# A change to a kernel

A Trainium2 kernel in raw Bass. Each change is traced through the code before it is run; then its result is given, and at the end why.

## The inputs

The reference program's inputs, by name, type and shape:

~~~text
x: float32 [6250, 256]
src: int32 [206250]
dst: int32 [206250]
edge_weight: float32 [206250]
L0_gnn_weight: float32 [256, 256]
L0_gnn_bias: float32 [256]
L0_mix_w_qkv: float32 [1536, 256]
L0_mix_w_out: float32 [256, 512]
L0_mix_b_out: float32 [256]
L0_ffn_router_w: float32 [8, 256]
L0_ffn_w1: float32 [8, 256, 256]
L0_ffn_b1: float32 [8, 256]
L0_ffn_w2: float32 [8, 256, 256]
L0_ffn_b2: float32 [8, 256]
~~~

## The kernel

This version passes the check below. Parts that the changes do not touch are left out, as marked.

~~~python
import concourse.bass as bass
from concourse import mybir
from contextlib import ExitStack
F32 = mybir.dt.float32
F32R = mybir.dt.float32r
I32 = mybir.dt.int32
ALU = mybir.AluOpType
ACT = mybir.ActivationFunctionType
AX = mybir.AxisListType
P = 128
N = 6250
D = 256
KD = D // P
TILES = -(-N // P)
FULL = N // P
LAST = N - FULL * P
NPAD = TILES * P
EDGES = 206250
EPT = 8
QT = 4
GE = EPT * P
GROUPS = -(-EDGES // GE)
REPEATED = GROUPS * GE - EDGES
COLS = GROUPS * EPT
QUADS = COLS // QT
SUMS = QT
ROWS = TILES * P + P
HEADS, DH = 8, 64
INNER = HEADS * DH
PAIRS = HEADS // 2
EXPERTS = 8
EPS = 1e-5
GB = GROUPS // 2
CH = 250
CHUNKS = N // CH
CT = 7
SLOTS = 4
class Chain:
    def __init__(self, eng, sem, base=0):
        self.eng, self.sem, self.base, self.n = eng, sem, base, 0
    def __call__(self, ins):
        self.n += 1
        ins.then_inc(self.sem, 1)
        self.eng.wait_ge(self.sem, self.base + self.n)
def over_tiles(eng, count, unroll, body):
    rounds = count // unroll
    with eng.Fori(0, rounds) as i:
        for u in range(unroll):
            body(i * unroll + u, u)
    for t in range(rounds * unroll, count):
        body(t, t % unroll)
def build(nc, x, src, dst, ew, src_rows, w_gnn, b_gnn, w_kvT, w_q, w_outT, b_out,
          w_routerT, w12, b1T, b2, out):
    ctx = ExitStack()
    with ctx:
        def sb(name, shape, dt=F32):
            return ctx.enter_context(nc.sbuf_tensor(name, shape, dt))
        def ps(name, shape):
            return ctx.enter_context(nc.psum_tensor(name, shape, F32))
        def sem(name):
            return ctx.enter_context(nc.semaphore(name))
        feat_rows = nc.dram_tensor("feat_rows", (ROWS, D), F32).ap()
        edge_sums = [nc.dram_tensor(f"edge_sums{r}", (ROWS, D), F32).ap() for r in range(SUMS)]
        acc = sb("acc", [P, TILES, D])
        xnT = sb("xnT", [P, KD, NPAD])
        wr = sb("wr", [P, KD, EXPERTS])
        b1_sb = sb("b1_sb", [P, EXPERTS, KD])
        b2_sb = sb("b2_sb", [EXPERTS, D])
        ident = sb("ident", [P, P])
        eps = sb("eps", [P, 1])
        first = ctx.enter_context(ExitStack())
        def early(name, shape, dt=F32):
            return first.enter_context(nc.sbuf_tensor(name, shape, dt))
        stats = early("stats", [P, 2 * CHUNKS, 6])
        ln = early("ln", [P, 6, TILES])
        edge_area = early("edge_area", [P, 3 * COLS + 4 * QT * D])
        src_tab = edge_area[:, 0:COLS]
# ... lines 78 to 99 left out
        brow = early("brow", [1, 3, D])
        ring = early("ring", [P, 2, KD, P])
        sq = early("sq", [P, 2, HEADS, DH])
        k_sb = early("k_sb", [P, INNER])
# ... lines 104 to 121 left out
        LOADS = 10
# ... lines 123 to 131 left out
        XC = 12
        with nc.Block() as block:
            @block.sync
            def _(sp):
                for c in range(FULL // XC):
                    sp.dma_start(acc[:, c * XC:(c + 1) * XC, :],
                                 x[c * XC * P:(c + 1) * XC * P, :].rearrange("(t p) d -> p t d", p=P)).then_inc(s_x[c], 16)
                sp.wait_ge(s_pad, 1)
                sp.dma_start(acc[0:LAST, FULL, :], x[FULL * P:N, :]).then_inc(s_x[4], 16)
                sp.dma_start(raw[0], dst).then_inc(s_dst, 16)
                sp.dma_start(raw[1], src).then_inc(s_dst, 16)
                n = 0
                for to, of in ((wkv[:, :, :], w_kvT.rearrange("(k p) e -> p k e", p=P)),
                               (ew_tab, ew),
                               (wg[:, :, :], w_gnn.rearrange("(k p) e -> p k e", p=P)),
                               (wq[:, :, :], w_q.rearrange("(k p) e -> p k e", p=P)),
                               (woT[:, :, :], w_outT.rearrange("(k p) e -> p k e", p=P)),
                               (wr[:, :, :], w_routerT.rearrange("(k p) e -> p k e", p=P)),
                               (b1_sb[:, :, :], b1T),
                               (b2_sb[:, :], b2),
                               (brow[:, 0, :], b_gnn), (brow[:, 1, :], b_out)):
                    sp.dma_start(to, of).then_inc(s_w, 16)
                    n += 16
                assert n == 16 * LOADS
                sp.wait_ge(s_pad, 2)
                for to in edge_sums[:SUMS // 2]:
                    sp.dma_start(to.rearrange("(t p) d -> p t d", p=P),
                                 zeros[:, :].unsqueeze(1).to_broadcast([P, ROWS // P, D])).then_inc(s_zero, 16)
                sp.dma_start(feat_rows[NPAD:ROWS, :], zeros[:, :]).then_inc(s_zero, 16)
                sp.wait_ge(s_w, n)
                sp.wait_ge(s_dst, 32)
            @block.gpsimd
            def _(pool):
                link = Chain(pool, s_pch)
                link(nc.gpsimd.memset(ident[:, :], 0.0))
                nc.gpsimd.affine_select(out=ident[:, :], in_=ident[:, :], compare_op=ALU.not_equal, fill=1.0, base=0,
                                        pattern=[[-1, P]], channel_multiplier=1).then_inc(s_const, 1)
                nc.gpsimd.iota(iota[:, :], pattern=[[1, P]], base=0, channel_multiplier=0,
                               allow_small_or_imprecise_dtypes=True).then_inc(s_const, 1)
                link(nc.gpsimd.memset(earlier[:, :], 1.0))
                nc.gpsimd.affine_select(out=earlier[:, :], in_=earlier[:, :], compare_op=ALU.is_gt, fill=0.0, base=0,
                                        pattern=[[-1, P]], channel_multiplier=1).then_inc(s_const, 1)
                nc.gpsimd.iota(spare[:, :], pattern=[[0, 1]], base=N, channel_multiplier=1,
                               allow_small_or_imprecise_dtypes=True).then_inc(s_const, 1)
                pool.wait_ge(s_dst, 32)
                nc.gpsimd.tensor_copy(src_tab, raw[1])
                nc.gpsimd.tensor_copy(dst_tab, raw[0]).then_inc(s_tabs, 1)
                pool.wait_ge(s_w, 16 * LOADS)
                tail = ew_tab[:, COLS - EPT:COLS]
                nc.gpsimd.affine_select(out=tail, in_=tail, compare_op=ALU.is_ge, fill=0.0, base=-REPEATED,
                                        pattern=[[P, EPT]], channel_multiplier=1).then_inc(s_const, 1)
                heads = wkv[:, :, :].rearrange("p k (h c) -> p (k h) c", c=DH)
                half = sq[:, :, :, :].rearrange("p a h c -> p (a h c)").rearrange("p (g c) -> p g c", c=DH // 2)
                n = DH // 2
                link(nc.gpsimd.tensor_tensor(half, heads[:, :, 0:n], heads[:, :, n:], ALU.add))
                while n > 1:
                    n //= 2
                    link(nc.gpsimd.tensor_tensor(half[:, :, 0:n], half[:, :, 0:n], half[:, :, n:2 * n], ALU.add))
                link(nc.gpsimd.tensor_scalar_mul(half[:, :, 0], half[:, :, 0], 1.0 / DH))
                link(nc.gpsimd.tensor_tensor(heads, heads, half[:, :, 0:1].to_broadcast([P, 4 * HEADS, DH]), ALU.subtract))
                link(nc.gpsimd.tensor_tensor(brow[:, 2, :], brow[:, 0, :], brow[:, 1, :], ALU.add))
            @block.vector
            def _(dve):
                nc.vector.memset(acc[:, FULL, :], 0.0).then_inc(s_pad, 1)
                link = Chain(dve, s_ch)
                nc.vector.memset(eps[:, :], EPS)
# ... lines 198 to 209 left out
                base = link.n
                def row(t, slot):
                    dve.wait_ge(s_turn, t + 1)
                    nc.vector.tensor_scalar(work[:, slot, :], acc[:, bass.ds(t, 1), :], ln[:, 0, bass.ds(t, 1)],
                                            ln[:, 1, bass.ds(t, 1)], ALU.subtract, ALU.mult).then_inc(s_row, 1)
                def chunk(c, kept):
                    dve.wait_ge(s_kept, kept)
                    dve.sem_inc(s_passed, 1)
                    for k in range(KD):
                        last = nc.vector.bn_stats(stats[:, bass.ds(c + k * CHUNKS, 1), :].rearrange("p c s -> p (c s)"),
                                                  xnT[:, k, bass.ds(c * CH, CH)])
                    return last
# ... lines 222 to 243 left out
            def _(act):
                act.wait_ge(s_var, 1)
                nc.scalar.activation(ln[:, 2, :], ln[:, 1, :], ACT.Sqrt, bias=eps[:, :]).then_inc(s_std, 1)
                def keep(t, slot):
                    act.wait_ge(s_turn, t + 3)
                    to = xnT[:, :, bass.ds(t * P, P)]
                    nc.scalar.copy(to, bank[slot][:, 0:D].rearrange("p (k n) -> p k n", k=KD)).then_inc(s_kept, 1)
                act.sem_inc(s_kept, 2)
                over_tiles(act, TILES, 2, keep)
                act.wait_ge(s_var, 2)
                for k in range(KD):
                    nc.scalar.activation(fm[:, k, 3:4], fm[:, k, 1:2], ACT.Sqrt, scale=N / (N - 1.0)).then_inc(s_std, 1)
            @block.tensor
            def _(pe):
                pe.wait_ge(s_const, 1)
                pe.sem_inc(s_turn, 2)
                def turn(t, slot):
                    pe.wait_ge(s_row, t + 1)
                    pe.wait_ge(s_kept, t + 1)
                    for k in range(KD):
                        last = nc.tensor.transpose(bank[slot][:, k * P:(k + 1) * P], work[:, slot, k * P:(k + 1) * P], ident[:, :])
                    last.then_inc(s_turn, 1)
                over_tiles(pe, TILES, 2, turn)
# ... lines 267 to 269 left out
        FS = 8
# ... lines 271 to 277 left out
        with nc.Block() as block:
            @block.vector
            def _(dve):
                def operand(t, slot):
                    dve.wait_ge(b_done, t + 1)
                    for k in range(KD):
                        last = nc.vector.tensor_scalar(ring[:, slot, k, :], xnT[:, k, bass.ds(t * P, P)], fm[:, k, 0:1],
                                                       fm[:, k, 3:4], ALU.subtract, ALU.mult)
                    last.then_inc(b_ready, 1)
                over_tiles(dve, TILES, 2, operand)
                link = Chain(dve, b_ch)
                dve.wait_ge(b_bt, 1)
                for b in range(2):
                    for m, op in ((0, ALU.min), (1, ALU.max)):
                        link(nc.vector.tensor_reduce(bcol[:, b, m:m + 1], bank[2 + b][0:GB, m * P:(m + 1) * P], AX.X, op))
                link(nc.vector.tensor_tensor(bcol_i[:, :, :], bcol[:, :, 1:2], bcol[:, :, 0:1], ALU.subtract))
                link(nc.vector.tensor_single_scalar(bcol_i[:, :, :], bcol_i[:, :, :], 7, ALU.arith_shift_right))
                nc.vector.tensor_copy(bcol[:, :, 1:2], bcol_i[:, :, :]).then_inc(b_bc, 1)
                dve.wait_ge(b_br, 1)
                nc.vector.tensor_copy(table[:, 0:GROUPS], bank[4][0:1, 0:GROUPS])
                nc.vector.tensor_reduce(table[:, GROUPS:], bank[4][0:1, 256:256 + GROUPS], AX.X, ALU.max)
                by_group = dst_tab.rearrange("p (g j) -> p g j", j=EPT)
                link(nc.vector.tensor_tensor(by_group, by_group, bank[6][:, 0:GROUPS].unsqueeze(2).to_broadcast([P, GROUPS, EPT]),
                                             ALU.subtract))
            @block.tensor
            def _(pe):
                pe.sem_inc(b_done, 2)
                def product(t, slot):
                    pe.wait_ge(b_ready, t + 1)
                    pe.wait_ge(b_copied, t + 1)
                    for k in range(KD):
                        last = nc.tensor.matmul(bank[slot][:, 0:D], ring[:, slot, k, :], wg[:, k, :], start=k == 0, stop=k == KD - 1)
                    last.then_inc(b_done, 1)
                over_tiles(pe, TILES, 2, product)
                for b in range(2):
                    for m in range(2):
                        last = nc.tensor.transpose(bank[2 + b][0:GB, m * P:(m + 1) * P], bounds[:, m, b * GB:(b + 1) * GB], ident[:, :])
                last.then_inc(b_bt, 1)
                pe.wait_ge(b_bc, 1)
                for m in range(2):
                    for b in range(2):
                        nc.tensor.matmul(bank[4][0:1, m * 256 + b * GB:m * 256 + (b + 1) * GB], bcol[:, b, m:m + 1],
                                         ident[0:GB, 0:GB], start=True, stop=True)
                for b in range(2):
                    last = nc.tensor.matmul(bank[6][:, b * GB:(b + 1) * GB], bcol[:, b, 0:1].to_broadcast([GB, P]),
                                            ident[0:GB, 0:GB], start=True, stop=True)
                last.then_inc(b_br, 1)
            @block.scalar
            def _(act):
                act.sem_inc(b_copied, 2)
                for stored in b_stored:
                    act.sem_inc(stored, 16)
                def rows(t, u, turn):
                    act.wait_ge(b_done, t + 3)
                    if u % 2 == 0:
                        act.wait_ge(b_stored[u // 2], turn * 16 + 16)
                    nc.scalar.copy(feat_out[:, u, :], bank[u % 2][:, 0:D]).then_inc(b_copied, 1)
                with act.Fori(0, TILES // FS) as i:
                    for u in range(FS):
                        rows(i * FS + u, u, i)
                rows(TILES - 1, 0, TILES // FS)
            @block.sync
            def _(sp):
                def by_tile(rows, count):
                    return rows.rearrange("(t p) d -> p t d", p=P), zeros[:, :].unsqueeze(1).to_broadcast([P, count, D])
                with sp.Fori(0, TILES // FS) as i:
                    for u in range(0, FS, 2):
                        t = i * FS + u
                        sp.wait_ge(b_copied, t + 4)
                        sp.dma_start(feat_rows[bass.ds(t * P, 2 * P), :].rearrange("(t p) d -> p t d", p=P),
                                     feat_out[:, u:u + 2, :]).then_inc(b_stored[u // 2], 16)
                        for sums in edge_sums[SUMS // 2:]:
                            sp.dma_start(*by_tile(sums[bass.ds(t * P, 2 * P), :], 2)).then_inc(s_zero, 16)
                sp.wait_ge(b_copied, TILES + 2)
                sp.dma_start(feat_rows[(TILES - 1) * P:TILES * P, :], feat_out[:, 0, :]).then_inc(b_stored[0], 16)
                for sums in edge_sums[SUMS // 2:]:
                    sp.dma_start(*by_tile(sums[(TILES - 1) * P:, :], ROWS // P - TILES + 1)).then_inc(s_zero, 16)
                sp.wait_ge(s_zero, 16 * (SUMS // 2 + 1 + SUMS // 2 * (TILES // 2 + 1)))
                for n, stored in enumerate(b_stored):
                    sp.wait_ge(stored, 16 * (TILES // FS + (2 if n == 0 else 1)))
# ... lines 358 to 364 left out
        expert_phase(nc, ctx, sb, sem, edge_sums=edge_sums, acc=acc, yT=xnT, w12=w12, wr=wr, b1_sb=b1_sb, b2_sb=b2_sb, ident=ident, eps=eps,
                     bank=bank, out=out)
def row_statistics(link, nc, stats, ln, rows, signal):
    even, odd = stats[:, 0:rows, 1], stats[:, 0:rows, 4]
    link(nc.vector.tensor_tensor(ln[:, 0, 0:rows], even, odd, ALU.add))
# ... lines 370 to 374 left out
    nc.vector.scalar_tensor_tensor(out=ln[:, 1, 0:rows], in0=ln[:, 3, 0:rows], scalar=0.25, in1=ln[:, 4, 0:rows], op0=ALU.mult,
                                   op1=ALU.add).then_inc(signal, 1)
def edge_phase(nc, sem, *, acc, xnT, src_tab, dst_tab, ew_tab, msg, src_row, same, onehot, joined, window,
               earlier, spare, clash, unused, target, src_rows, wkv, wq, woT,
# ... lines 379 to 382 left out
    QPI = 4
    ITERS = QUADS // QPI
# ... lines 385 to 411 left out
    mm_added = sem("c_mixed_added")
    act_waits = sem("c_act_waits_passed")
    sp_waits = sem("c_sync_waits_passed")
    def slot_free(eng, v, u):
        if not isinstance(v, int) or v:
            for j in range(QT):
                eng.wait_ge(scattered[j], (v * QPI + u - (QPI - 1)) * 16)
    def back(v, u):
        return (v, u - 1) if u else (v - 1, QPI - 1)
# ... lines 421 to 425 left out
    with nc.Block() as block:
        @block.sync
        def _(sp):
            def load(v, i, h):
                sp.wait_ge(built, v * QPI + h * 2 + 2)
                sp.sem_inc(sp_waits, 1)
                row = src_rows[bass.ds((i * 2 + h) * GE, GE)].unsqueeze(0).to_broadcast([P, GE])
                sp.dma_start(src_row[:, 2 * h:2 * h + 2, :, :].rearrange("p u j e -> p (u j e)"), row).then_inc(rows_in[h], 16)
                sp.wait_ge(m_done, (v * 2 + h) * 4 + 4)
                sp.sem_inc(sp_waits, 1)
                start = sp.value_load(table[0:1, bass.ds(i * 2 + h, 1)], min_val=0, max_val=N - 1)
                sp.dma_start(window[:, h, :], feat_rows[bass.ds(start, P), :]).then_inc(win_in[h], 16)
            with sp.Fori(0, ITERS) as i:
                load(i, i, 0)
                load(i, i, 1)
            def again(w, v):
                sp.wait_ge(shifted, w)
                sp.sem_inc(sp_waits, 1)
                with sp.Fori(0, ITERS) as i:
                    load(v + i, i, 0)
                    load(v + i, i, 1)
            further_passes(sp, again)
        @block.gpsimd
        def _(pool):
            def scatter(v, u):
                pool.wait_ge(m_kept, (v * QPI + u) * 2 + 4)
                pool.sem_inc(pool_waits, 1)
                pool.wait_ge(aimed, v * QPI + u + 1)
                pool.sem_inc(pool_waits, 1)
                for j in range(QT):
                    if not isinstance(v, int) or u:
                        pool.wait_ge(scattered[j], (v * QPI + u) * 16)
                        pool.sem_inc(pool_waits, 1)
                    nc.gpsimd.indirect_dma_start(
                        out=edge_sums[j], out_offset=bass.IndirectOffsetOnAxis(ap=target[:, u, j:j + 1], axis=0),
                        in_=msg[:, u, j, :], in_offset=None, compute_op=ALU.add).then_inc(scattered[j], 16)
            pool_waits = sem("c_pool_waits_passed")
            for u in range(QPI):
                scatter(0, u)
            with pool.Fori(1, ITERS) as i:
                for u in range(QPI):
                    scatter(i, u)
            def again(w, v):
                with pool.Fori(0, ITERS) as i:
                    for u in range(QPI):
                        scatter(v + i, u)
                for r in range(SUMS):
                    pool.wait_ge(scattered[r], (v + ITERS) * (QPI * 16))
                    pool.sem_inc(pool_waits, 1)
            for r in range(SUMS):
                pool.wait_ge(scattered[r], ITERS * QPI * 16)
                pool.sem_inc(pool_waits, 1)
            further_passes(pool, again)
        @block.tensor
# ... lines 480 to 568 left out
        def _(act):
# ... lines 570 to 572 left out
            def keep_joined(v, u):
                q = v * QPI + u
                act.wait_ge(j_done, q + 3)
                nc.scalar.copy(joined[:, u % 2, :, :].rearrange("p j e -> p (j e)"), jbank[:, :]).then_inc(j_kept, 1)
            def rows(v, u):
                q = v * QPI + u
                slot_free(act, v, u)
                for b in range(2):
                    act.wait_ge(m_done, q * 2 + b + 9)
                    nc.scalar.copy(msg[:, u, 2 * b:2 * b + 2, :].rearrange("p j d -> p (j d)"), mbank[b][:, :]).then_inc(m_kept, 1)
            def keys(i):
                act.wait_ge(kv_done, i + 1)
                nc.scalar.activation(sq[:, 0, :, :].rearrange("p h c -> p (h c)"), kb[:, :], ACT.Square)
                nc.scalar.activation(sq[:, 1, :, :].rearrange("p h c -> p (h c)"), vb[:, :], ACT.Square).then_inc(sq_done, 1)
                act.wait_ge(dots_done, i + 1)
                nc.scalar.copy(k_sb[:, :], kb[:, :]).then_inc(k_kept, 1)
            def deviations(i):
                act.wait_ge(ss_done, i + 1)
                nc.scalar.activation(hs[:, 1, :], hs[:, 0, :], ACT.Sqrt, bias=eps[:, :], scale=1.0 / DH).then_inc(sd_done, 1)
            def operand(t):
                nc.scalar.copy(ring[:, 0, :, :], xnT[:, :, bass.ds(t * P, P)]).then_inc(ring_ready, 1)
            def attention(i, u):
                if u == 1:
# ... lines 596 to 599 left out
            def mixing(i, u):
                if u == 0:
                    act.wait_ge(mm_done, i + 1 - TILES)
                    act.sem_inc(act_waits, 1)
                    operand(i + 1 - TILES)
            def step(v, first=False, other=None):
# ... lines 606 to 621 left out
            for q in range(PAIRS):
                act.wait_ge(p_done, q + 1)
                nc.scalar.copy(pq_sb[:, q, :], (kb, vb)[q % 2][:, 0:D]).then_inc(p_kept, 1)
            act.wait_ge(mix_done, 1)
            nc.scalar.copy(mix[:, :, :], mm[:, :].rearrange("p (k d) -> p k d", k=KD)).then_inc(mix_kept, 1)
            operand(0)
            with act.Fori(TILES, 2 * TILES - 1) as i:
# ... lines 629 to 639 left out
        def _(dve):
# ... lines 641 to 658 left out
            def targets(v, i, u):
# ... lines 660 to 671 left out
                link(nc.vector.scalar_tensor_tensor(out=off, in0=sources, scalar=spare[:, :], in1=hit,
                                                    op0=ALU.subtract, op1=ALU.mult))
                nc.vector.tensor_tensor(target[:, u, :], sources, off, ALU.subtract).then_inc(aimed, 1)
            def squares(i):
                dve.wait_ge(sq_done, i + 1)
                nc.vector.tensor_reduce(hs[:, 0, :], sq[:, :, :, :].rearrange("p a h c -> p (a h) c"), AX.X,
                                        ALU.add).then_inc(ss_done, 1)
            def values(i):
                link = Chain(dve, c_ch, i * 2)
# ... lines 681 to 686 left out
            def attention(i, u):
                if u == 0 and not isinstance(i, int):
                    values(i - 1)
                if u == 3:
                    squares(i)
            def mixed(i, u):
                if u == 2:
                    dve.wait_ge(mm_done, i + 1 - TILES)
                    to = acc[:, bass.ds(i - TILES, 1), :].rearrange("p t d -> p (t d)")
                    nc.vector.tensor_tensor(to, to, mm[:, 0:D], ALU.add).then_inc(mm_added, 1)
            def step(v, i, first=False, other=None):
                for u in range(QPI):
                    build(v, i, u)
                    if u or not first:
                        targets(*back(v, u)[:1], *back(i, u))
                    if other:
                        other(v, u)
            step(0, 0, True, attention)
            with dve.Fori(1, TILES) as i:
                step(i, i, False, attention)
            values(TILES - 1)
# ... lines 708 to 712 left out
            last.then_inc(dots_kept, 1)
            with dve.Fori(TILES, 2 * TILES) as i:
                step(i, i, False, mixed)
            with dve.Fori(2 * TILES, ITERS) as i:
                step(i, i)
            targets(ITERS - 1, ITERS - 1, QPI - 1)
            def again(w, v):
                dve.wait_ge(built, v * QPI + 4)
                for h in range(2):
                    dve.wait_ge(win_in[h], v * 16)
                nc.vector.tensor_scalar_add(dst_tab, dst_tab, -float(P))
                nc.vector.tensor_scalar(table[:, 0:GROUPS], table[:, 0:GROUPS], float(P), N - 1.0, ALU.add, ALU.min
                                        ).then_inc(shifted, 1)
                dve.wait_ge(shifted, w)
                step(v, 0, True)
                with dve.Fori(1, ITERS) as i:
                    step(v + i, i)
                targets(v + (ITERS - 1), ITERS - 1, QPI - 1)
            further_passes(dve, again)
def expert_phase(nc, ctx, sb, sem, *, edge_sums, acc, yT, w12, wr, b1_sb, b2_sb, ident, eps, bank, out):
    w_high = sb("w_high", [P, 2, EXPERTS, KD, D], F32R)
    w_low = sb("w_low", [P, 2, EXPERTS, KD, D], F32R)
    router = sb("router", [P, 5, TILES, EXPERTS])
    route1 = sb("route1", [P, 4, TILES])
    rank = sb("rank", [P, EXPERTS])
    combT = sb("combT", [EXPERTS, 2, P])
    comb1 = sb("comb1", [P, 2, EXPERTS])
    with ExitStack() as routing:
        def temp(name, shape):
            return routing.enter_context(nc.sbuf_tensor(name, shape, F32))
        stats = temp("chunk_stats", [P, CT, 6])
        ln = temp("chunk_ln", [P, 6, CT])
        raw_w = temp("raw_w", [P, KD, D])
        parts = temp("parts", [P, SLOTS, CT, D])
        y_row = temp("y_row", [P, 2, D])
        ring = temp("y_ring", [P, 2, KD, P])
        route(nc, sem, edge_sums=edge_sums, acc=acc, yT=yT, w12=w12, w_high=w_high, w_low=w_low, raw_w=raw_w,
              parts=parts, y_row=y_row, ring=ring, wr=wr, ident=ident, eps=eps, stats=stats, ln=ln, router=router,
              route1=route1, rank=rank, bank=bank)
    hidden = sb("hidden", [P, 2, KD, 2 * P])
    h_high = sb("h_high", [P, 2, KD, 2 * P], F32R)
    h_low = sb("h_low", [P, 2, KD, 2 * P], F32R)
    y_high = sb("y_high", [P, 2, KD, 2 * P], F32R)
    y_low = sb("y_low", [P, 2, KD, 2 * P], F32R)
    PARTS = ((1, 0), (0, 1), (0, 0))
    PAIR_COUNT = -(-TILES // 2)
    c_staged = sem("f_weights_staged")
    c_turned = sem("f_weights_turned")
    c_kept = sem("f_weights_kept")
    y_high_made = sem("f_operand_high_part_ready")
    y_made = sem("f_operand_ready")
    l1_done = sem("f_hidden_ready")
    gelued = sem("f_gelu_ready")
    h_high_made = sem("f_gelu_high_part_ready")
    h_made = sem("f_gelu_parts_ready")
    l2_done = sem("f_output_ready")
    added = sem("f_output_added")
    b_done = sem("f_bias_ready")
    bias_added = sem("f_bias_added")
    stored = sem("f_stored")
    hp = [bank[0], bank[1]]
    op = [bank[2], bank[3]]
    ctb, bb = bank[4], bank[5]
    h_parts, y_parts, w_parts = (h_high, h_low), (y_high, y_low), (w_high, w_low)
    def over_pairs(eng, pair):
        full = TILES // 2
        rounds = (full - 1) // 2
        with eng.Fori(0, rounds) as i:
            for u in range(2):
                pair(i * 2 + u, u, 2, 2)
        for p in range(rounds * 2, PAIR_COUNT):
            pair(p, p % 2, 2 if p < full else 1, 2 if p + 1 < full else 1 if p + 1 < PAIR_COUNT else 0)
    with nc.Block() as block:
        @block.tensor
        def _(pe):
            def layer1(p, slot, tiles, e):
                n = p * EXPERTS + e
                if e == 0:
                    pe.wait_ge(y_made, p + 1)
                pe.wait_ge(gelued, n + 1)
                for h in range(KD):
                    products = [(a, b, k) for a, b in PARTS for k in range(KD)]
                    for m, (a, b, k) in enumerate(products):
                        last = nc.tensor.matmul(hp[e % 2][:, h * D:h * D + tiles * P], w_parts[a][:, 0, e, k, h * P:(h + 1) * P],
                                                y_parts[b][:, slot, k, 0:tiles * P], start=m == 0, stop=m == len(products) - 1)
                last.then_inc(l1_done, 1)
            def layer2(p, tiles, e):
                n = p * EXPERTS + e
                pe.wait_ge(h_made, n + 3)
                pe.wait_ge(added, n + 1)
                for t in range(tiles):
                    products = [(a, b, k) for a, b in PARTS for k in range(KD)]
                    for m, (a, b, k) in enumerate(products):
                        last = nc.tensor.matmul(op[e % 2][:, t * D:(t + 1) * D], h_parts[a][:, e % 2, k, t * P:(t + 1) * P],
                                                w_parts[b][:, 1, e, k, :], start=m == 0, stop=m == len(products) - 1)
                last.then_inc(l2_done, 1)
            def pair(p, slot, tiles, after):
                pe.wait_ge(c_staged, p + 1)
                for t in range(tiles):
                    last = nc.tensor.transpose(ctb[0:EXPERTS, t * P:(t + 1) * P], comb1[:, t, :], ident[:, :])
                last.then_inc(c_turned, 1)
                for e in range(EXPERTS):
                    if e + 1 < EXPERTS:
                        layer1(p, slot, tiles, e + 1)
                    elif after:
                        layer1(p + 1, 1 - slot, after, 0)
                    if e == 2:
                        pe.wait_ge(c_kept, p + 1)
                        for t in range(tiles):
                            last = nc.tensor.matmul(bb[:, t * D:(t + 1) * D], combT[:, t, :], b2_sb[:, :], start=True, stop=True)
                        last.then_inc(b_done, 1)
                    layer2(p, tiles, e)
            layer1(0, 0, 2, 0)
            over_pairs(pe, pair)
        @block.scalar
        def _(act):
            act.sem_inc(gelued, 2)
            def pair(p, slot, tiles, after):
                for e in range(EXPERTS):
                    n = p * EXPERTS + e
                    act.wait_ge(l1_done, n + 1)
                    act.wait_ge(h_made, n + 1)
                    for h in range(KD):
                        last = nc.scalar.activation(hidden[:, e % 2, h, 0:tiles * P], hp[e % 2][:, h * D:h * D + tiles * P],
                                                    ACT.Gelu, bias=b1_sb[:, e, h:h + 1])
                    last.then_inc(gelued, 1)
            over_pairs(act, pair)
        @block.vector
        def _(dve):
            dve.sem_inc(added, 2)
            dve.sem_inc(h_made, 2)
            dve.sem_inc(l2_done, 2)
            def operand(p, slot, tiles):
                high, low = (part[:, slot, :, 0:tiles * P] for part in y_parts)
                of = yT[:, :, bass.ds(p * 2 * P, tiles * P)]
                nc.vector.tensor_copy(high, of).then_inc(y_high_made, 1)
                dve.wait_ge(y_high_made, p + 1)
                nc.vector.tensor_tensor(low, of, high.bitcast(F32), ALU.subtract).then_inc(y_made, 1)
            def stage(p, tiles):
                nc.vector.tensor_copy(comb1[:, 0:tiles, :], router[:, 4, bass.ds(p * 2, tiles), :]).then_inc(c_staged, 1)
            def split(p, tiles, e):
                n = p * EXPERTS + e
                high, low = (part[:, e % 2, :, 0:tiles * P] for part in h_parts)
                of = hidden[:, e % 2, :, 0:tiles * P]
                dve.wait_ge(gelued, n + 3)
                dve.wait_ge(l2_done, n + 1)
                nc.vector.tensor_copy(high, of).then_inc(h_high_made, 1)
                dve.wait_ge(h_high_made, n + 1)
                nc.vector.tensor_tensor(low, of, high.bitcast(F32), ALU.subtract).then_inc(h_made, 1)
            def pair(p, slot, tiles, after):
                for e in range(EXPERTS):
                    n = p * EXPERTS + e
                    if e + 1 < EXPERTS:
                        split(p, tiles, e + 1)
                    elif after:
                        split(p + 1, after, 0)
                    if e == 0:
                        dve.wait_ge(c_turned, p + 1)
                        nc.vector.tensor_copy(combT[:, 0:tiles, :], ctb[0:EXPERTS, 0:tiles * P].rearrange("e (t n) -> e t n", t=tiles)
                                              ).then_inc(c_kept, 1)
                    dve.wait_ge(l2_done, n + 3)
                    dve.wait_ge(added, n + 2)
                    for t in range(tiles):
                        to = acc[:, bass.ds(p * 2 + t, 1), :].rearrange("p t d -> p (t d)")
                        last = nc.vector.scalar_tensor_tensor(
                            out=to, in0=op[e % 2][:, t * D:(t + 1) * D],
                            scalar=router[:, 4, bass.ds(p * 2 + t, 1), e:e + 1].rearrange("p t e -> p (t e)"),
                            in1=to, op0=ALU.mult, op1=ALU.add)
                    last.then_inc(added, 1)
                    if e == 4:
                        dve.wait_ge(b_done, p + 1)
                        dve.wait_ge(added, n + 3)
                        to = acc[:, bass.ds(p * 2, tiles), :]
                        nc.vector.tensor_tensor(to, to, bb[:, 0:tiles * D].rearrange("p (t d) -> p t d", t=tiles), ALU.add
                                                ).then_inc(bias_added, 1)
                        dve.wait_ge(bias_added, p + 1)
                        if after:
                            dve.wait_ge(l1_done, p * EXPERTS + 1)
                            operand(p + 1, 1 - slot, after)
                            stage(p + 1, after)
            stage(0, 2)
            operand(0, 0, 2)
            split(0, 2, 0)
            over_pairs(dve, pair)
        @block.sync
        def _(sp):
            with sp.Fori(0, FULL // 2) as p:
                sp.wait_ge(added, p * EXPERTS + EXPERTS + 2)
                sp.dma_start(out[bass.ds(p * 2 * P, 2 * P), :].rearrange("(t p) d -> p t d", p=P), acc[:, bass.ds(p * 2, 2), :]
                             ).then_inc(stored, 16)
            sp.wait_ge(added, PAIR_COUNT * EXPERTS + 2)
            sp.dma_start(out[FULL * P:N, :], acc[0:LAST, FULL, :]).then_inc(stored, 16)
            sp.wait_ge(stored, 16 * PAIR_COUNT)
def route(nc, sem, *, edge_sums, acc, yT, w12, w_high, w_low, raw_w, parts, y_row, ring, wr, ident, eps, stats, ln,
          router, route1, rank, bank):
    loaded = [sem(f"e_sum_loaded{r}") for r in range(SUMS)]
    used = sem("e_sum_added")
    summed = sem("e_chunk_summed")
    pool_waits = sem("e_pool_waits_passed")
    row_added = sem("e_row_added")
    w_in = sem("e_expert_weights_loaded")
    ch = sem("e_vector_chain")
    var = sem("e_variance_ready")
    std = sem("e_deviation_ready")
    row = sem("e_row_ready")
    turned = sem("e_row_turned")
    kept = sem("e_row_kept")
    ringed = sem("e_operand_ready")
    logit = sem("e_logits_ready")
    logit_kept = sem("e_logits_kept")
    shifted = sem("e_logits_shifted")
    exped = sem("e_exponentials_ready")
    probs, one1, one2, tmp, comb = (router[:, i, :, :] for i in range(5))
    top, top2, den, inv = (route1[:, i, :] for i in range(4))
    def wide(a):
        return a.unsqueeze(2).to_broadcast([P, TILES, EXPERTS])
    rounded = sem("e_expert_weights_rounded")
    w_split = sem("e_expert_weights_split")
    ranked = sem("e_ranks_made")
    with nc.Block() as block:
        @block.sync
        def _(sp):
            with sp.Fori(0, TILES // CT) as c:
                for r in range(SUMS):
                    sp.wait_ge(used, c * SUMS + r + 1)
                    sp.dma_start(parts[:, r % SLOTS, :, :], edge_sums[r][bass.ds(c * (CT * P), CT * P), :].rearrange("(t p) d -> p t d", p=P)
                                 ).then_inc(loaded[r], 16)
        @block.gpsimd
        def _(pool):
            nc.gpsimd.iota(rank[:, :], pattern=[[-1, EXPERTS]], base=EXPERTS, channel_multiplier=0,
                           allow_small_or_imprecise_dtypes=True).then_inc(ranked, 1)
            high, low = (w[:, :, :, :, :].rearrange("p l e k n -> p (l e) (k n)") for w in (w_high, w_low))
            whole = raw_w[:, :, :].rearrange("p k n -> p (k n)")
            def load(n):
                nc.gpsimd.dma_start(raw_w[:, :, :], w12[bass.ds(n, 1), :, :].rearrange("o (k p) n -> p (o k) n", p=P)).then_inc(w_in, 16)
            def split(n):
                pool.wait_ge(w_in, n * 16 + 16)
                pool.sem_inc(pool_waits, 1)
                to = high[:, bass.ds(n, 1), :].rearrange("p o n -> p (o n)")
                nc.gpsimd.tensor_copy(to, whole).then_inc(rounded, 1)
                pool.wait_ge(rounded, n + 1)
                pool.sem_inc(pool_waits, 1)
                nc.gpsimd.tensor_tensor(low[:, bass.ds(n, 1), :].rearrange("p o n -> p (o n)"), whole, to.bitcast(F32), ALU.subtract
                                        ).then_inc(w_split, 1)
                pool.wait_ge(w_split, n + 1)
                pool.sem_inc(pool_waits, 1)
            pool.sem_inc(used, SLOTS)
            with pool.Fori(0, TILES // CT) as c:
                load(c * 2)
                for r in range(SUMS):
                    pool.wait_ge(loaded[r], c * 16 + 16)
                    pool.wait_ge(used, c * SUMS + r + SLOTS)
                    pool.sem_inc(pool_waits, 1)
                    to = acc[:, bass.ds(c * CT, CT), :]
                    nc.gpsimd.tensor_tensor(to, to, parts[:, r % SLOTS, :, :], ALU.add).then_inc(used, 1)
                split(c * 2)
                load(c * 2 + 1)
                split(c * 2 + 1)
            for n in range(2 * (TILES // CT), 2 * EXPERTS):
                load(n)
                split(n)
        def before(t, j):
            return t + 1 if j else t + 2
        @block.vector
        def _(dve):
            dve.sem_inc(logit_kept, 2)
            dve.sem_inc(row_added, 2)
            LINKS = 8
            with dve.Fori(0, TILES // CT) as c:
                link = Chain(dve, ch, c * LINKS)
                dve.wait_ge(used, c * SUMS + SUMS + SLOTS)
                dve.sem_inc(summed, 1)
                for j in range(CT):
                    last = nc.vector.bn_stats(stats[:, j, :], acc[:, bass.ds(c * CT + j, 1), :].rearrange("p t d -> p (t d)"))
                link(last)
                row_statistics(link, nc, stats, ln, CT, var)
                dve.wait_ge(std, c + 1)
                link(nc.vector.reciprocal(ln[:, 1, 0:CT], ln[:, 2, 0:CT]))
                assert link.n == LINKS
                def normalise(j):
                    t, slot = c * CT + j, j % 2
                    dve.wait_ge(turned, before(t, j))
                    dve.wait_ge(row_added, before(t, j))
                    nc.vector.tensor_scalar(y_row[:, slot, :], acc[:, bass.ds(t, 1), :].rearrange("p t d -> p (t d)"),
                                            ln[:, 0, j:j + 1], ln[:, 1, j:j + 1], ALU.subtract, ALU.mult).then_inc(row, 1)
                def add(j):
                    t = c * CT + j
                    dve.wait_ge(row, t + 1)
                    to = acc[:, bass.ds(t, 1), :].rearrange("p t d -> p (t d)")
                    nc.vector.tensor_tensor(to, to, y_row[:, j % 2, :], ALU.add).then_inc(row_added, 1)
                def logits(j):
                    t = c * CT + j
                    dve.wait_ge(logit, t + 3)
                    nc.vector.tensor_copy(router[:, 0, bass.ds(t, 1), :].rearrange("p t e -> p (t e)"),
                                          bank[2 + j % 2][:, 0:EXPERTS]).then_inc(logit_kept, 1)
                for j in range(CT + 2):
                    if j < CT:
                        normalise(j)
                    if 1 <= j <= CT:
                        add(j - 1)
                    if j >= 2:
                        logits(j - 2)
            link = Chain(dve, ch, TILES // CT * LINKS)
            dve.wait_ge(logit_kept, TILES + 2)
            link(nc.vector.tensor_reduce(top, probs, AX.X, ALU.max))
            nc.vector.tensor_tensor(tmp, probs, wide(top), ALU.subtract).then_inc(shifted, 1)
            dve.wait_ge(exped, 1)
            link(nc.vector.tensor_reduce(den, comb, AX.X, ALU.add))
            link(nc.vector.reciprocal(inv, den))
            link(nc.vector.tensor_tensor(probs, comb, wide(inv), ALU.mult))
            dve.wait_ge(ranked, 1)
            by_rank = rank[:, :].unsqueeze(1).to_broadcast([P, TILES, EXPERTS])
            for n, (best, one) in enumerate(((top, one1), (top2, one2))):
                of = probs if n == 0 else comb
                link(nc.vector.tensor_reduce(best, of, AX.X, ALU.max))
                link(nc.vector.tensor_tensor(tmp, of, wide(best), ALU.is_equal))
                link(nc.vector.tensor_tensor(tmp, tmp, by_rank, ALU.mult))
                link(nc.vector.tensor_reduce(den, tmp, AX.X, ALU.max))
                link(nc.vector.tensor_tensor(one, tmp, wide(den), ALU.is_equal))
                if n == 0:
                    link(nc.vector.scalar_tensor_tensor(out=comb, in0=one, scalar=-2.0, in1=probs, op0=ALU.mult, op1=ALU.add))
            link(nc.vector.tensor_tensor(den, top, top2, ALU.add))
            link(nc.vector.tensor_scalar_max(den, den, 1e-12))
            link(nc.vector.reciprocal(inv, den))
            link(nc.vector.tensor_tensor(tmp, one1, one2, ALU.add))
            link(nc.vector.tensor_tensor(tmp, tmp, probs, ALU.mult))
            link(nc.vector.tensor_tensor(comb, tmp, wide(inv), ALU.mult))
        @block.tensor
        def _(pe):
            pe.sem_inc(turned, 2)
            pe.sem_inc(logit, 2)
            with pe.Fori(0, TILES // CT) as c:
                for j in range(CT + 1):
                    if j < CT:
                        t, slot = c * CT + j, j % 2
                        pe.wait_ge(row, t + 1)
                        pe.wait_ge(kept, before(t, j))
                        for k in range(KD):
                            last = nc.tensor.transpose(bank[slot][:, k * P:(k + 1) * P], y_row[:, slot, k * P:(k + 1) * P], ident[:, :])
                        last.then_inc(turned, 1)
                    if j:
                        t, slot = c * CT + j - 1, (j - 1) % 2
                        pe.wait_ge(ringed, t + 1)
                        pe.wait_ge(logit_kept, before(t, j - 1))
                        for k in range(KD):
                            last = nc.tensor.matmul(bank[2 + slot][:, 0:EXPERTS], ring[:, slot, k, :], wr[:, k, :],
                                                    start=k == 0, stop=k == KD - 1)
                        last.then_inc(logit, 1)
        @block.scalar
        def _(act):
            act.sem_inc(kept, 2)
            with act.Fori(0, TILES // CT) as c:
                act.wait_ge(var, c + 1)
                nc.scalar.activation(ln[:, 2, 0:CT], ln[:, 1, 0:CT], ACT.Sqrt, bias=eps[:, :]).then_inc(std, 1)
                for j in range(CT):
                    t, slot = c * CT + j, j % 2
                    turned_tile = bank[slot][:, 0:D].rearrange("p (k n) -> p k n", k=KD)
                    act.wait_ge(logit, before(t, j))
                    act.wait_ge(turned, t + 3)
                    nc.scalar.copy(ring[:, slot, :, :], turned_tile).then_inc(ringed, 1)
                    nc.scalar.copy(yT[:, :, bass.ds(t * P, P)], turned_tile).then_inc(kept, 1)
            act.wait_ge(shifted, 1)
            nc.scalar.activation(comb, tmp, ACT.Exp).then_inc(exped, 1)
def kernel(**inputs):
    import numpy as np
    import concourse.bacc as bacc
    from concourse.bass_utils import run_bass_kernel_spmd
    def a(name):
        return np.ascontiguousarray(inputs[name])
    def grouped(v):
        return np.concatenate([v[:(GROUPS - 1) * GE], v[EDGES - GE:]])
    def by_partition(v):
        return np.ascontiguousarray(grouped(v).reshape(COLS, P).T)
    qkv = a("L0_mix_w_qkv")
    arrays = {
        "x": a("x"), "src": by_partition(a("src")), "dst": by_partition(a("dst")), "ew": by_partition(a("edge_weight")),
        "src_rows": grouped(a("src")),
        "w_gnn": a("L0_gnn_weight"), "b_gnn": a("L0_gnn_bias").reshape(1, D),
        "w_kvT": np.ascontiguousarray(qkv[INNER:].T), "w_q": np.ascontiguousarray(qkv[:INNER]),
        "w_outT": np.ascontiguousarray(a("L0_mix_w_out").T), "b_out": a("L0_mix_b_out").reshape(1, D),
        "w_routerT": np.ascontiguousarray(a("L0_ffn_router_w").T), "w12": np.concatenate([a("L0_ffn_w1"), a("L0_ffn_w2")]),
        "b1T": np.ascontiguousarray(a("L0_ffn_b1").reshape(EXPERTS, KD, P).transpose(2, 0, 1)), "b2": a("L0_ffn_b2"),
    }
    nc = bacc.Bacc("TRN2", target_bir_lowering=False, num_devices=1)
    args = [nc.dram_tensor(f"in_{n}", v.shape, mybir.dt.from_np(v.dtype), kind="ExternalInput").ap() for n, v in arrays.items()]
    out = nc.dram_tensor("out_0", (N, D), F32, kind="ExternalOutput").ap()
    build(nc, *args, out)
    r = run_bass_kernel_spmd(nc, [{f"in_{n}": v for n, v in arrays.items()}], core_ids=[0])
    return r.results[0]["out_0"]
~~~

## The check

Each version is built for the chip and then run in the instruction-level simulator with its race detector on. The run must end, and the outputs must be finite and agree with the reference within bounds. A version can fail by a data race, a semaphore race, a deadlock, NaN or inf, wrong values, a read of memory that it has not written, or a refusal by the build. The simulator fills memory that was never written with NaN and refuses most reads of bytes that still belong to an earlier tile.

## Change 1, to the kernel above

~~~diff
--- before.py
+++ after.py
@@ -34,7 +34,6 @@
 CH = 250
 CHUNKS = N // CH
 CT = 7
-SLOTS = 4
 class Chain:
     def __init__(self, eng, sem, base=0):
         self.eng, self.sem, self.base, self.n = eng, sem, base, 0
@@ -742,12 +741,11 @@
             return routing.enter_context(nc.sbuf_tensor(name, shape, F32))
         stats = temp("chunk_stats", [P, CT, 6])
         ln = temp("chunk_ln", [P, 6, CT])
-        raw_w = temp("raw_w", [P, KD, D])
-        parts = temp("parts", [P, SLOTS, CT, D])
+        raw_w = temp("raw_w", [P, 2, KD * D])
         y_row = temp("y_row", [P, 2, D])
         ring = temp("y_ring", [P, 2, KD, P])
         route(nc, sem, edge_sums=edge_sums, acc=acc, yT=yT, w12=w12, w_high=w_high, w_low=w_low, raw_w=raw_w,
-              parts=parts, y_row=y_row, ring=ring, wr=wr, ident=ident, eps=eps, stats=stats, ln=ln, router=router,
+              y_row=y_row, ring=ring, wr=wr, ident=ident, eps=eps, stats=stats, ln=ln, router=router,
               route1=route1, rank=rank, bank=bank)
     hidden = sb("hidden", [P, 2, KD, 2 * P])
     h_high = sb("h_high", [P, 2, KD, 2 * P], F32R)
@@ -903,14 +901,14 @@
             sp.wait_ge(added, PAIR_COUNT * EXPERTS + 2)
             sp.dma_start(out[FULL * P:N, :], acc[0:LAST, FULL, :]).then_inc(stored, 16)
             sp.wait_ge(stored, 16 * PAIR_COUNT)
-def route(nc, sem, *, edge_sums, acc, yT, w12, w_high, w_low, raw_w, parts, y_row, ring, wr, ident, eps, stats, ln,
+def route(nc, sem, *, edge_sums, acc, yT, w12, w_high, w_low, raw_w, y_row, ring, wr, ident, eps, stats, ln,
           router, route1, rank, bank):
-    loaded = [sem(f"e_sum_loaded{r}") for r in range(SUMS)]
-    used = sem("e_sum_added")
+    added = [sem(f"e_sum_added{i}") for i in range(2)]
+    w_in = [sem(f"e_expert_weights_loaded{i}") for i in range(2)]
+    act_waits = sem("e_act_waits_passed")
     summed = sem("e_chunk_summed")
     pool_waits = sem("e_pool_waits_passed")
     row_added = sem("e_row_added")
-    w_in = sem("e_expert_weights_loaded")
     ch = sem("e_vector_chain")
     var = sem("e_variance_ready")
     std = sem("e_deviation_ready")
@@ -932,60 +930,55 @@
     with nc.Block() as block:
         @block.sync
         def _(sp):
-            with sp.Fori(0, TILES // CT) as c:
-                for r in range(SUMS):
-                    sp.wait_ge(used, c * SUMS + r + 1)
-                    sp.dma_start(parts[:, r % SLOTS, :, :], edge_sums[r][bass.ds(c * (CT * P), CT * P), :].rearrange("(t p) d -> p t d", p=P)
-                                 ).then_inc(loaded[r], 16)
+            def load(n, slot):
+                sp.wait_ge(w_split, n + 1)
+                sp.dma_start(raw_w[:, slot, :].rearrange("p (o k n) -> p o k n", o=1, k=KD),
+                             w12[bass.ds(n, 1), :, :].rearrange("o (k p) n -> p o k n", p=P)).then_inc(w_in[slot], 16)
+            over_tiles(sp, 2 * EXPERTS, 2, load)
         @block.gpsimd
         def _(pool):
             nc.gpsimd.iota(rank[:, :], pattern=[[-1, EXPERTS]], base=EXPERTS, channel_multiplier=0,
                            allow_small_or_imprecise_dtypes=True).then_inc(ranked, 1)
-            high, low = (w[:, :, :, :, :].rearrange("p l e k n -> p (l e) (k n)") for w in (w_high, w_low))
-            whole = raw_w[:, :, :].rearrange("p k n -> p (k n)")
-            def load(n):
-                nc.gpsimd.dma_start(raw_w[:, :, :], w12[bass.ds(n, 1), :, :].rearrange("o (k p) n -> p (o k) n", p=P)).then_inc(w_in, 16)
-            def split(n):
-                pool.wait_ge(w_in, n * 16 + 16)
-                pool.sem_inc(pool_waits, 1)
-                to = high[:, bass.ds(n, 1), :].rearrange("p o n -> p (o n)")
-                nc.gpsimd.tensor_copy(to, whole).then_inc(rounded, 1)
-                pool.wait_ge(rounded, n + 1)
-                pool.sem_inc(pool_waits, 1)
-                nc.gpsimd.tensor_tensor(low[:, bass.ds(n, 1), :].rearrange("p o n -> p (o n)"), whole, to.bitcast(F32), ALU.subtract
-                                        ).then_inc(w_split, 1)
-                pool.wait_ge(w_split, n + 1)
-                pool.sem_inc(pool_waits, 1)
-            pool.sem_inc(used, SLOTS)
-            with pool.Fori(0, TILES // CT) as c:
-                load(c * 2)
+            def add(c, half, turn, r):
+                if r or not isinstance(turn, int) or turn:
+                    pool.wait_ge(added[half], (turn * SUMS + r) * 16)
+                    pool.sem_inc(pool_waits, 1)
+                nc.gpsimd.dma_start(acc[:, bass.ds(c * CT, CT), :],
+                                    edge_sums[r][bass.ds(c * (CT * P), CT * P), :].rearrange("(t p) d -> p t d", p=P),
+                                    accum_op=ALU.add).then_inc(added[half], 16)
+            def two(i):
                 for r in range(SUMS):
-                    pool.wait_ge(loaded[r], c * 16 + 16)
-                    pool.wait_ge(used, c * SUMS + r + SLOTS)
-                    pool.sem_inc(pool_waits, 1)
-                    to = acc[:, bass.ds(c * CT, CT), :]
-                    nc.gpsimd.tensor_tensor(to, to, parts[:, r % SLOTS, :, :], ALU.add).then_inc(used, 1)
-                split(c * 2)
-                load(c * 2 + 1)
-                split(c * 2 + 1)
-            for n in range(2 * (TILES // CT), 2 * EXPERTS):
-                load(n)
-                split(n)
+                    for half in range(2):
+                        add(i * 2 + half, half, i, r)
+            two(0)
+            with pool.Fori(1, TILES // CT // 2) as i:
+                two(i)
+            for r in range(SUMS):
+                add(TILES // CT - 1, 0, TILES // CT // 2, r)
+        high, low = (w[:, :, :, :, :].rearrange("p l e k n -> p (l e) (k n)") for w in (w_high, w_low))
+        def part(of, n):
+            return of[:, bass.ds(n, 1), :].rearrange("p o n -> p (o n)")
         def before(t, j):
             return t + 1 if j else t + 2
         @block.vector
         def _(dve):
+            dve.sem_inc(w_split, 2)
             dve.sem_inc(logit_kept, 2)
             dve.sem_inc(row_added, 2)
             LINKS = 8
-            with dve.Fori(0, TILES // CT) as c:
+            def low_part(n, slot):
+                dve.wait_ge(rounded, n + 1)
+                nc.vector.tensor_tensor(part(low, n), raw_w[:, slot, :], part(high, n).bitcast(F32), ALU.subtract).then_inc(w_split, 1)
+            def chunk(c, half, turn):
                 link = Chain(dve, ch, c * LINKS)
-                dve.wait_ge(used, c * SUMS + SUMS + SLOTS)
+                dve.wait_ge(added[half], (turn + 1) * (SUMS * 16))
                 dve.sem_inc(summed, 1)
                 for j in range(CT):
                     last = nc.vector.bn_stats(stats[:, j, :], acc[:, bass.ds(c * CT + j, 1), :].rearrange("p t d -> p (t d)"))
                 link(last)
                 row_statistics(link, nc, stats, ln, CT, var)
+                for slot in range(2):
+                    low_part(c * 2 + slot, slot)
                 dve.wait_ge(std, c + 1)
                 link(nc.vector.reciprocal(ln[:, 1, 0:CT], ln[:, 2, 0:CT]))
                 assert link.n == LINKS
@@ -1012,6 +1005,12 @@
                         add(j - 1)
                     if j >= 2:
                         logits(j - 2)
+            with dve.Fori(0, TILES // CT // 2) as i:
+                for half in range(2):
+                    chunk(i * 2 + half, half, i)
+            chunk(TILES // CT - 1, 0, TILES // CT // 2)
+            for n in range(2 * (TILES // CT), 2 * EXPERTS):
+                low_part(n, n % 2)
             link = Chain(dve, ch, TILES // CT * LINKS)
             dve.wait_ge(logit_kept, TILES + 2)
             link(nc.vector.tensor_reduce(top, probs, AX.X, ALU.max))
@@ -1061,7 +1060,13 @@
         @block.scalar
         def _(act):
             act.sem_inc(kept, 2)
+            def high_part(n, slot, turn):
+                act.wait_ge(w_in[slot], turn * 16 + 16)
+                act.sem_inc(act_waits, 1)
+                nc.scalar.copy(part(high, n), raw_w[:, slot, :]).then_inc(rounded, 1)
             with act.Fori(0, TILES // CT) as c:
+                for slot in range(2):
+                    high_part(c * 2 + slot, slot, c)
                 act.wait_ge(var, c + 1)
                 nc.scalar.activation(ln[:, 2, 0:CT], ln[:, 1, 0:CT], ACT.Sqrt, bias=eps[:, :]).then_inc(std, 1)
                 for j in range(CT):
@@ -1071,6 +1076,8 @@
                     act.wait_ge(turned, t + 3)
                     nc.scalar.copy(ring[:, slot, :, :], turned_tile).then_inc(ringed, 1)
                     nc.scalar.copy(yT[:, :, bass.ds(t * P, P)], turned_tile).then_inc(kept, 1)
+            for n in range(2 * (TILES // CT), 2 * EXPERTS):
+                high_part(n, n % 2, n // 2)
             act.wait_ge(shifted, 1)
             nc.scalar.activation(comb, tmp, ACT.Exp).then_inc(exped, 1)
 def kernel(**inputs):
~~~

### Trace

1. The diff, hunk by hunk.
   - Constants: `SLOTS` is removed.
   - `expert_phase`: `parts` goes (4·7·256·4 = 28 KiB per partition). `raw_w` becomes `[P, 2, KD * D]`, growing from 2 to 4 KiB.
   - `route` header: `loaded`, `used` and the single `w_in` go. `added[2]`, `w_in[2]` and `act_waits` arrive.
   - Sync: it now loads `w12` into `raw_w[:, slot, :]`, gated by `w_split`.
   - Pool: accumulating DMAs from `edge_sums[r]` into `acc`, counted by `added[half]`.
   - Vector: `sem_inc(w_split, 2)`, a new `low_part`, and the loop body becomes `chunk(c, half, turn)`, called in halves plus a tail.
   - Scalar: `high_part` writes `w_high` and increments `rounded`, in the loop and in a tail.

2. Names and space. The printed code that used `SLOTS`, `parts`, `used` and `loaded` is all inside the removed lines. `rounded`, `w_split`, `ranked`, `summed` and `pool_waits` are still created in kept lines. `part`, `high` and `low` are assigned before the vector and scalar blocks, and the generator is unpacked once. SBUF falls by 26 KiB. Six semaphores go and five arrive.

3. Trip counts. `TILES` = 49, `CT` = 7, so there are 7 chunks. Pool runs `two(0)` for chunks 0 and 1, `Fori(1, 3)` for 2 to 5, then chunk 6 as half 0, turn 3. Vector runs `Fori(0, 3)` for chunks 0 to 5, then `chunk(6, 0, 3)`. Half 0 holds chunks 0, 2, 4, 6 and half 1 holds 1, 3, 5. The two engines agree.

4. Can two accumulates meet on the same bytes of `acc`? The Trainium skill warns that an accumulating DMA reads and later writes its destination with nothing holding the bytes, so the earlier DMA's semaphore must be awaited. Here `pool.wait_ge(added[half], (turn * SUMS + r) * 16)` precedes every add except r = 0 of turn 0. For chunk 0 the waits are none, 16, 32, 48; for chunk 2 they are 64, 80, 96, 112; for chunk 6 they are 192, 208, 224, 240. Each equals the full total of all earlier DMAs on that semaphore, so one DMA per semaphore is in flight. The two halves in flight target different chunks, for example tiles 0 to 6 and 7 to 13. The ordering holds.

5. Does vector read `acc` too early? `dve.wait_ge(added[half], (turn + 1) * (SUMS * 16))` asks 64 for chunks 0 and 1, 192 for chunks 4 and 5, and 256 for chunk 6. Half 0 gives 16 DMAs · 16 = 256 in total and half 1 gives 192. Could a fifth DMA's partial counts complete the 64? It is issued only after Pool has itself seen 64, so no. Vector may wait after the count has moved past 64, which still means the first four landed. `bn_stats`, `normalise` and `add` touch only the chunk's own tiles, while later DMAs touch other chunks.

6. Legality of the accumulating DMA. The skill ties accumulation during DMA to the GpSimd queue, and the call is `nc.gpsimd.dma_start(..., accum_op=ALU.add)`, float32 to float32. Both sides are `[128, 7, 256]` with a contiguous last dimension, and dim 0 is partitions. The source reaches row 49·128 = 6272, inside `ROWS` = 6400. Each destination element is named once. About 896 runs of 1 KiB per DMA is modest. Whether the builder spells the keyword `accum_op` is not settled by any printed line. The scatters use `compute_op` on a different call.

7. Weight ring, write side. Load n waits `w_split >= n + 1`, with 2 seeded. n = 0 waits 1 and n = 1 waits 2, both from the seed. n = 2 waits 3, which needs `low_part(0)`; n = 15 waits 16, which needs `low_part(13)`. Slot n % 2 was last read by `high_part(n - 2)` and `low_part(n - 2)`. The latter runs after `rounded >= n - 1`, which is the former's completion, so both readers are finished before the overwrite. `over_tiles(sp, 16, 2, load)` gives 8 rounds with no remainder.

8. Weight ring, read side. Scalar waits `w_in[slot] >= turn * 16 + 16`. For chunk c, n = 2c + slot is that slot's c-th load, so the wait is 16 at c = 0, 64 at c = 3 and 112 at c = 6. The tail n = 14, 15 has turn 7 and waits 128, equal to 8 loads of 16. Is any `w_in[slot]` increment unordered with the wait before it? The next load on that slot follows `w_split`, which follows `rounded`, which follows Scalar's copy issued after its wait. There is one DMA in flight per semaphore. Vector reads `raw_w` with no direct wait on `w_in`; `rounded >= n + 1` comes from a copy that waited for the data.

9. New operands. `nc.scalar.copy(part(high, n), raw_w[:, slot, :])` writes 512 F32R elements in SBUF from F32, with Copy present in every table set. `part(high, n).bitcast(F32)` matches the old form of `to`. Vector's two SBUF inputs both start at partition 0, so the quadrant hazard does not arise. `raw_w` is viewed as `p (o k n)` with o = 1 and k = 2, hence n = 256, matching `w12[n]` as p, o, k, n. The element order is k then n, as in the old `(k n)` view. If Scalar's rounding differed from Pool's, the residual in `low` is taken from the stored `high`, so the sum stays close.

10. Deadlock question. In chunk c Scalar runs both `high_part`s before `var`, and Vector runs both `low_part`s before `std`. Chunk 0's loads need only Vector's seed, issued ahead of any wait. At c = 3, loads 6 and 7 need `low_part(4)` and `low_part(5)`, done in chunk 2. Vector's `low_part(6)` needs `rounded` 7, from Scalar after it finishes chunk 2's copies. Those depend on `turned` and `logit`, whose producers Vector served in chunk 2 before leaving it. In the tail, Scalar's `high_part(14)` needs load 14, hence `low_part(12)` of chunk 6, already done. Vector's `low_part(14)` then needs `rounded` 15, and Scalar leaves its loop once PE finishes logits that Vector has already awaited. `shifted` comes later. No cycle appears.

11. The chain count. `chunk` still starts `Chain` at `c * LINKS`. `low_part` increments only `w_split`, so `link.n` keeps its 8, and the closing base 7·8 = 56 holds. `row_statistics` is partly left out but unchanged. The interposed `low_part`s touch neither `ln` nor `stats`.

12. Removed waits. Pool used to write `acc`, `w_high` and `w_low` in this block. Now the `acc` DMAs are awaited by Vector, and the splits are Scalar and Vector instructions inside the block, consumed by the next block. `rank` is still awaited through `ranked`.

13. Weighing. No fault was followed to a failure. The riskiest new access is the repeated accumulate into `acc`; it is closed by `pool.wait_ge(added[half], (turn * SUMS + r) * 16)` together with Vector's `(turn + 1) * (SUMS * 16)`. The remaining doubt is builder acceptance of the accumulating DMA. The forecast is a pass.

Verdict before the run: it passes the check (chance of passing: 84 in 100).

### Result

The version passed the check.

## Why change 1 passed

A near version failed with a semaphore race:

~~~text
SemaphoreRace: DVE (I-5000) waits for semaphore $166 e_sum_added0 >= 64, which can be met by Pool (I-4923) (incremented it to 16), Pool (I-4949) (incremented it to 32), Pool (I-4959) (incremented it to 48), Pool (I-4969) (incremented it to 64) and also by Pool (I-4923) (incremented it to 16), Pool (I-4949) (incremented it to 32), Pool (I-4959) (incremented it to 48), Pool (I-4923) (incremented it to 80): on hardware the wait may pass after either.
~~~

From that version to this one:

~~~diff
--- before.py
+++ after.py
@@ -941,5 +941,5 @@
                            allow_small_or_imprecise_dtypes=True).then_inc(ranked, 1)
             def add(c, half, turn, r):
-                if r:
+                if r or not isinstance(turn, int) or turn:
                     pool.wait_ge(added[half], (turn * SUMS + r) * 16)
                     pool.sem_inc(pool_waits, 1)
@@ -947,8 +947,11 @@
                                     edge_sums[r][bass.ds(c * (CT * P), CT * P), :].rearrange("(t p) d -> p t d", p=P),
                                     accum_op=ALU.add).then_inc(added[half], 16)
-            with pool.Fori(0, TILES // CT // 2) as i:
+            def two(i):
                 for r in range(SUMS):
                     for half in range(2):
                         add(i * 2 + half, half, i, r)
+            two(0)
+            with pool.Fori(1, TILES // CT // 2) as i:
+                two(i)
             for r in range(SUMS):
                 add(TILES // CT - 1, 0, TILES // CT // 2, r)
~~~

The easiest break is the count on `added[half]`. One semaphore serves all of a half's accumulating DMAs, and Vector reads `acc` after `dve.wait_ge(added[half], (turn + 1) * (SUMS * 16))`. That 64 means four landed sums only if no fifth DMA can add to it before those four have landed.

The guard `if r or not isinstance(turn, int) or turn:` ensures this. At r = 0 of turn 1, Pool waits for 1·4·16 = 64, so the fourth DMA has landed. `two(0)` is peeled with an int 0, so only the first DMA of each half goes unguarded.

In the near version, `if r:` skipped that wait. The message shows it: 64 met by `I-4923`, `I-4949`, `I-4959`, `I-4969`, or by the first three plus `I-4923` again, the next trip's r = 0. Vector could then start before `I-4969` had landed. The two DMAs write different chunks, so the fault is the shared count, not overlapping bytes.

The message names this rule as a wait that different increments can meet. The Trainium skill's page on DMA supports it for hardware: DMAs in flight on one semaphore can fill each other's count. No chip run is shown.

The weight ring holds likewise: `sp.wait_ge(w_split, n + 1)` lets one load per slot be outstanding.

The trace in hindsight. The forecast was right. Step 5 decided it: it asked whether a fifth DMA's counts could complete the 64, and closed it with Pool's own wait for 64, listed in step 4 for chunk 2. That is the fault of the near version.



Step 11 rests partly on `row_statistics`, which is partly left out; the change does not touch it. Step 6 left open whether the builder accepts `accum_op`; the pass settles that for the build and simulator. Step 9's rounding question is settled only within the check's bounds.

To carry over. When a loop issues accumulating DMAs that share one semaphore, check that the first DMA of each later trip also waits for the last DMA of the trip before, or is ordered after the reader's wait; otherwise a reader's total can be met by the wrong set of increments.
